# A change to a kernel

A Trainium2 kernel in raw Bass. Each change is traced through the code before it is run; then its result is given, and at the end why.

## The inputs

From the reference program:

~~~python
kernel_name = 'mk_hybrid_d1_jaxref_r8_e00b52'
~~~

The reference program's inputs, by name, type and shape:

~~~text
L0_attn_a_x: float32 [8, 512, 128]
L0_attn_a_w_qkv: float32 [3072, 128]
L0_attn_a_w_fproj: float32 [64, 32]
L0_attn_a_b_fproj: float32 [64]
L0_attn_a_w_out: float32 [128, 1024]
L0_attn_a_b_out: float32 [128]
L0_attn_b_wq: float32 [128, 128]
L0_attn_b_bq: float32 [128]
L0_attn_b_wk: float32 [128, 128]
L0_attn_b_bk: float32 [128]
L0_attn_b_wv: float32 [128, 128]
L0_attn_b_bv: float32 [128]
L0_attn_b_wo: float32 [128, 128]
L0_attn_b_bo: float32 [128]
L0_ffn_w1: float32 [512, 128]
L0_ffn_b1: float32 [512]
L0_ffn_w2: float32 [128, 512]
L0_ffn_b2: float32 [128]
~~~

## The kernel

This version passes the check below. Parts that the changes do not touch are left out, as marked.

~~~python
from contextlib import ExitStack
import numpy as np
import concourse.bass as bass
from concourse import mybir
F32 = mybir.dt.float32
F16 = mybir.dt.float16
ALU = mybir.AluOpType
ACT = mybir.ActivationFunctionType
AX = mybir.AxisListType
P = 128
BATCH, SEQ, DIM = 8, 512, 128
TOKENS = BATCH * SEQ
TILES = TOKENS // P
BLOCK = 512
TPB = BLOCK // P
BLOCKS = TOKENS // BLOCK
EPS = 1e-5
WSCALE = 64.0
A_HEADS, A_HEAD = 16, 64
A_INNER = A_HEADS * A_HEAD
A_PAIRS = A_HEADS // 2
# ... lines 22 to 24 left out
B_HEADS, B_HEAD, CHUNK = 16, 8, 128
CHUNKS = SEQ // CHUNK
B_GROUPS = B_HEADS // 4
B_SCALE = float(B_HEAD) ** -0.5
HIDDEN = 512
HT = HIDDEN // P
def at_least(eng, sem, value):
    if not isinstance(value, int) or value > 0:
        eng.wait_ge(sem, value)
# ... lines 34 to 36 left out
    def sb(self, name, shape, dt):
        return self.ctx.enter_context(self.nc.sbuf_tensor(f"{self.tag}_{name}", shape, dt))
    def ps(self, name, shape):
        return self.ctx.enter_context(self.nc.psum_tensor(f"{self.tag}_{name}", shape, F32))
    def sem(self, name):
        return self.ctx.enter_context(self.nc.semaphore(f"{self.tag}_{name}"))
class Norm:
    def __init__(self, s, ident, minus_half, bank):
        self.ident, self.minus_half, self.bank = ident, minus_half, bank
# ... lines 46 to 61 left out
        half, st = DIM // 2, self.stats
# ... lines 63 to 96 left out
def three_products(pe, out, stat_hi, stat_lo, mov_hi, mov_lo, first=True, last=True):
    pe.matmul(out, stat_hi, mov_hi, start=first, stop=False)
    pe.matmul(out, stat_hi, mov_lo, start=False, stop=False)
    return pe.matmul(out, stat_lo, mov_hi, start=False, stop=last)
def prepare(nc, d, x_all, ident, minus_half, wa, wf, wb):
    SLICE = 5 * A_INNER // BLOCKS
# ... lines 103 to 140 left out
        done = s.sem("done")
# ... lines 142 to 189 left out
            dve.tensor_reduce(wf["alpha1"][:], w1_raw[:], AX.X, ALU.add,
                              apply_absolute_value=True).then_inc(alpha1_sum, 1)
# ... lines 192 to 197 left out
            dve.tensor_scalar(wf["alpha1"][:], wf["alpha1"][:], 1.0 / DIM, None, ALU.mult).then_inc(done, 1)
# ... lines 199 to 253 left out
def attention_a(nc, x_all, ident, wa):
# ... lines 255 to 257 left out
    HQ = 2
    HEADCOLS = A_HEAD + 1
    Q_COPIES, K_COPIES = 8, 4
    with ExitStack() as ctx:
# ... lines 262 to 270 left out
        v_hi = s.sb("v_hi", [P, 2, TPB, 2, HEADCOLS], F16)
        v_lo = s.sb("v_lo", [P, 2, TPB, 2, A_HEAD], F16)
# ... lines 273 to 276 left out
        inv_sum = s.sb("inv_sum", [P, 2, HQ], F32)
        heads_out = s.sb("heads_out", [P, 2, TPB, P], F32)
# ... lines 279 to 282 left out
        pv = s.ps("pv", [P, 4, P])
        side = s.ps("side", [P, SEQ])
# ... lines 285 to 290 left out
        pv_ready = s.sem("pv_ready")
        inv_ready = s.sem("inv_ready")
        pv_taken = s.sem("pv_taken")
        side_ready = s.sem("side_ready")
# ... lines 295 to 335 left out
        def is_last(g, steps=1):
            return isinstance(g, int) and g >= STEPS - steps
        def is_first(g):
            return isinstance(g, int) and g == 0
# ... lines 340 to 375 left out
            def project_v(n):
                w = bass.ds(n % A_PAIRS * P, P)
                for t in range(TPB):
                    x = bass.ds(n // A_PAIRS * SEQ + t * P, P)
                    done = three_products(pe, side[:, t * P:(t + 1) * P], xt_hi[:, x], xt_lo[:, x],
                                          w_hi[:, V, w], w_lo[:, V, w])
                done.then_inc(side_ready, 1)
# ... lines 383 to 515 left out
            def value_full(n, count):
                act.wait_ge(side_ready, count + 1)
                at_least(act, v_split, n)
                act.activation(v_full[:], side[:], ACT.Copy, scale=1.0 / WSCALE).then_inc(v_copied, 1)
            def value_hi(n, par):
                act.wait_ge(v_copied, n + 1)
                at_least(act, pv_ready, 4 * n - 4)
                act.activation(v_hi[:, par, :, :, 0:A_HEAD], v_full[:].rearrange("p (t h c) -> p t h c", t=TPB, h=2),
                               ACT.Copy).then_inc(v_hi_ready, 1)
# ... lines 525 to 556 left out
        def _(pool):
# ... lines 558 to 568 left out
            def value_lo(n, par):
                pool.wait_ge(v_hi_ready, n + 1)
                pool.tensor_tensor(v_lo[:, par, :, :, :].rearrange("p t h c -> p (t h) c"),
                                   v_full[:].rearrange("p (a c) -> p a c", c=A_HEAD),
                                   v_hi[:, par, :, :, 0:A_HEAD].rearrange("p t h c -> p (t h) c"),
                                   ALU.subtract).then_inc(v_split, 1)
# ... lines 575 to 586 left out
            def ahead():
# ... lines 588 to 595 left out
        def _(dve):
# ... lines 597 to 605 left out
            def normalise(g, par, u):
                h, half = u // 2, u % 2
# ... lines 608 to 621 left out
            def add_out(p, count, before):
                dve.wait_ge(side_ready, count + 1)
                dve.wait_ge(side_taken, before)
                x4 = x_all[:, bass.ds(p // A_PAIRS * TPB, TPB), :].rearrange("p t c -> p (t c)")
# ... lines 626 to 652 left out
            def ahead():
# ... lines 654 to 664 left out
def feed_forward(nc, x_all, ident, minus_half, w, tag):
    with ExitStack() as ctx:
# ... lines 667 to 669 left out
        hidden = s.sb("hidden", [P, 2, HT, BLOCK], F32)
        hidden_hi = s.sb("hidden_hi", [P, 2, HT, BLOCK], F16)
        hidden_lo = s.sb("hidden_lo", [P, 2, HT, BLOCK], F16)
        scaled = s.sb("scaled", [P, TPB, DIM], F32)
        turn_bank = s.ps("turn_bank", [P, BLOCK])
        up = s.ps("up", [P, HT, BLOCK])
        down = s.ps("down", [P, TPB, DIM])
# ... lines 677 to 683 stand in the diff
        scaled_ready = s.sem("scaled_ready")
        summed = s.sem("summed")
        def x_block(n):
# ... lines 687 to 695 left out
        def has(n):
            return not isinstance(n, int) or n < BLOCKS
        block = ctx.enter_context(nc.Block())
        @block.tensor
        def _(pe):
            def expand(n, par):
                pe.wait_ge(norm.xt_ready, n + 1)
                for j in range(HT):
                    if not (isinstance(n, int) and n == 0):
                        pe.wait_ge(gelu_ready, HT * n - HT + j + 1)
                    hid = slice(j * P, (j + 1) * P)
                    pe.matmul(up[:, j, :], w["sign1"][:, hid], xt_hi[:, par, :], start=True, stop=False)
                    pe.matmul(up[:, j, :], w["sign1"][:, hid], xt_lo[:, par, :], start=False,
                              stop=True).then_inc(up_ready, 1)
            def contract(n, par):
                pe.wait_ge(hidden_split, HT * n + HT)
                pe.wait_ge(down_free, n + 1)
                for t in range(TPB):
                    tok = slice(t * P, (t + 1) * P)
                    for j in range(HT):
                        pe.matmul(down[:, t, :], hidden_hi[:, par, j, tok], w["sign2"][:, j, :], start=(j == 0),
                                  stop=False)
                        mm = pe.matmul(down[:, t, :], hidden_lo[:, par, j, tok], w["sign2"][:, j, :], start=False,
                                       stop=(j == HT - 1))
                mm.then_inc(down_ready, 1)
            def step(n, par):
                if has(n + 1):
                    expand(n + 1, 1 - par)
# ... lines 724 to 743 stand in the diff
                if has(n + 2):
                    norm.act_hi(act, n + 2, xt_hi[:, par, :])
            norm.act_hi(act, 0, xt_hi[:, 0, :])
            norm.act_hi(act, 1, xt_hi[:, 1, :])
            activate(0, 0)
            steps(act, step)
        @block.gpsimd
# ... lines 751 to 757 stand in the diff
                if has(n + 4):
                    norm.pool_rstd(pool, n + 4)
                if has(n + 1):
# ... lines 761 to 764 left out
            steps(pool, step)
        @block.vector
        def _(dve):
# ... lines 768 to 784 stand in the diff
                    norm.dve_apply(dve, n + 3, x_block(n + 3))
                if has(n + 4):
                    norm.dve_moments(dve, n + 4, x_block(n + 4))
                combine(n)
            dve.sem_inc(down_free, 1)
            dve.sem_inc(summed, 1)
            norm.dve_moments(dve, 0, x_block(0))
            for n in range(3):
                norm.dve_apply(dve, n, x_block(n))
# ... lines 794 to 799 stand in the diff
    UNITS = 2 * CHUNKS
# ... lines 801 to 808 stand in the diff
        xt_hi = s.sb("xt_hi", [P, SEQ], F16)
        xt_lo = s.sb("xt_lo", [P, SEQ], F16)
        xm = s.sb("xm", [P, CHUNKS], F32)
        xm_hi = s.sb("xm_hi", [P, CHUNKS], F16)
        xm_lo = s.sb("xm_lo", [P, CHUNKS], F16)
        full = s.sb("full", [P, B_GROUPS, SEQ], F32)
        lower = s.sb("lower", [P, B_GROUPS, SEQ], F16)
        q_stack = s.sb("q_stack", [P, 2, B_GROUPS, SEQ], F16)
        k_stack = s.sb("k_stack", [P, B_GROUPS, SEQ], F16)
        k_heads = s.sb("k_heads", [P, 2, B_GROUPS, 4, SEQ], F16)
        km_full = s.sb("km_full", [P, B_GROUPS, CHUNKS], F32)
# ... lines 820 to 823 left out
        v_hi = s.sb("v_hi", [P, 2, CHUNKS, B_HEADS, VC], F16)
        v_lo = s.sb("v_lo", [P, 2, CHUNKS, B_HEADS, B_HEAD], F16)
        vm_full = s.sb("vm_full", [INTER, DIM], F32)
# ... lines 827 to 832 left out
        inter_inv = s.sb("inter_inv", [P, INTER], F32)
        inter_probs = s.sb("inter_probs", [P, CHUNKS + 1, INTER], F32)
        at_hi = s.sb("at_hi", [INTER, SEQ], F16)
        at_lo = s.sb("at_lo", [INTER, SEQ], F16)
        inter_out = s.sb("inter_out", [P, 2, CHUNKS, DIM], F32)
        neg_max = s.sb("neg_max", [P, 2, UH], F32)
        probs = s.sb("probs", [P, 2, UH, CHUNK], F32)
# ... lines 840 to 854 stand in the diff
        scores_ready = s.sem("scores_ready")
        max_ready = s.sem("max_ready")
        exp_ready = s.sem("exp_ready")
# ... lines 858 to 860 left out
        pv_ready = s.sem("pv_ready")
        inv_ready = s.sem("inv_ready")
        intra_ready = s.sem("intra_ready")
        out_ready = s.sem("out_ready")
# ... lines 865 to 874 left out
        inter_steps = s.sem("inter_steps")
        inter_exp_ready = s.sem("inter_exp_ready")
        at_hi_ready = s.sem("at_hi_ready")
# ... lines 878 to 900 stand in the diff
            return isinstance(b, int) and b == SEQS - 1
        def is_first(b):
            return isinstance(b, int) and b == 0
        def run(eng, ahead, step, tail):
            ahead()
            step(0, 0)
            with eng.Fori(0, (SEQS - 4) // 2) as i:
# ... lines 908 to 920 left out
        def _(pe):
            def bank_free(n, item):
                _, by_dve, by_act = uses(n, item)
                at_least(pe, dve_took, by_dve)
                at_least(pe, act_took, by_act)
            def turn_x(n):
                bank_free(n, "xt")
                pe.wait_ge(norm.normed_ready, TPB * n + TPB)
                for t in range(TPB):
                    mm = pe.transpose(side[:, t * P:(t + 1) * P], norm.normed[:, t, :], ident[:])
                mm.then_inc(side_ready, 1)
            def project(name, g, n):
                bank_free(n, f"{name}{g}")
                rows = slice(g * P, (g + 1) * P)
# ... lines 935 to 947 stand in the diff
                    tok = slice(c * P, (c + 1) * P)
                    mm = three_products(pe, side[:, tok], xt_hi[:, tok], xt_lo[:, tok], w["v_hi"][:], w["v_lo"][:])
                mm.then_inc(side_ready, 1)
            def inter_scores(n, par):
                bank_free(n, "si")
                pe.wait_ge(stack_ready, 8 * n + 8)
                pe.wait_ge(km_steps, 6 * n + 6)
                for c in range(CHUNKS):
                    for g in range(B_GROUPS):
                        at = (c * B_GROUPS + g) * 16
                        mm = pe.matmul(side[:, at:at + 16], q_stack[:, par, g, c * P:(c + 1) * P],
# ... lines 959 to 972 stand in the diff
                pe.wait_ge(inter_steps, 5 * n + 5)
                for c in range(CHUNKS):
                    mm = pe.transpose(side[:, c * P:(c + 1) * P],
                                      inter_probs[:, c:c + 2, :].rearrange("p c i -> p (c i)"), ident[:])
                mm.then_inc(side_ready, 1)
            def inter_product(n):
                bank_free(n, "io")
                pe.wait_ge(vm_steps, 2 * n + 2)
                for c in range(CHUNKS):
                    tok = slice(c * P, (c + 1) * P)
                    mm = three_products(pe, side[:, tok], at_hi[:, tok], at_lo[:, tok], vm_hi[:], vm_lo[:])
# ... lines 984 to 990 stand in the diff
            def project_out(p):
                bank_free(p, "op")
                for c in range(CHUNKS):
                    tok = slice(c * P, (c + 1) * P)
                    mm = three_products(pe, side[:, tok], ot_hi[:, tok], ot_lo[:, tok], w["o_hi"][:], w["o_lo"][:])
                mm.then_inc(side_ready, 1)
            def score(b, par, u):
                c, half = u // 2, u % 2
# ... lines 999 to 1002 left out
                for j in range(2):
                    g = 2 * half + j
                    mm = pe.matmul(scores[:, u % 2, 4 * j:4 * j + 4, :], q_stack[:, par, g, c * P:(c + 1) * P],
                                   k_heads[:, par, g, :, c * P:(c + 1) * P], start=True, stop=True)
                mm.then_inc(scores_ready, 1)
            def turn(b, u):
                pe.wait_ge(exp_ready, UH * (UNITS * b + u + 1))
                at_least(pe, pt_split, UNITS * b + u)
                for h in range(UH):
                    mm = pe.transpose(pt[:, h, :], probs[:, u % 2, h, :], ident[:])
                mm.then_inc(pt_ready, 1)
            def values(b, par, u):
                c, half = u // 2, u % 2
                if u == 0:
                    pe.wait_ge(v_split, b + 1)
                pe.wait_ge(pt_split, UNITS * b + u + 1)
                at_least(pe, intra_ready, UNITS * b + u)
                for h in range(UH):
                    hh = UH * half + h
                    p_hi, p_lo = pt_hi[:, u % 2, h, :], pt_lo[:, u % 2, h, :]
                    pe.matmul(pv[:, h, 0:VC], p_hi, v_hi[:, par, c, hh, :], start=True, stop=False)
                    pe.matmul(pv[:, h, 0:B_HEAD], p_hi, v_lo[:, par, c, hh, :], start=False, stop=False)
                    mm = pe.matmul(pv[:, h, 0:VC], p_lo, v_hi[:, par, c, hh, :], start=False, stop=True)
                mm.then_inc(pv_ready, 1)
            def step(b, par):
                nxt = 1 - par
# ... lines 1029 to 1043 stand in the diff
                    if not (is_last(b) and u >= UNITS - 2):
                        score(b2, par if u < UNITS - 2 else nxt, u2)
                    if not is_last(b):
# ... lines 1047 to 1058 stand in the diff
                    for g in range(B_GROUPS):
                        project(name, g, 0)
                key_means(0)
# ... lines 1062 to 1069 stand in the diff
                values(SEQS - 1, 1, UNITS - 1)
                turn_out(SEQS - 1, 1)
                project_out(SEQS - 1)
            run(pe, ahead, step, tail)
        @block.scalar
        def _(act):
            def x_hi(n):
                act.wait_ge(side_ready, all_of(n, "xt") + 1)
                act.activation(xt_hi[:], side[:], ACT.Copy).then_inc(norm.hi_ready, 1)
            def biased(name, g, n):
                i = g + (0 if name == "k" else B_GROUPS)
                act.wait_ge(side_ready, all_of(n, f"{name}{g}") + 1)
                at_least(act, stack_ready, 8 * n + i - 3)
                act.activation(full[:, g, :], side[:], ACT.Identity, bias=w[f"bias_{name}"][:, g:g + 1],
                               scale=(1.0 if name == "k" else B_SCALE) / WSCALE).then_inc(act_took, 1)
            def inter_exps(n):
                act.wait_ge(inter_steps, 5 * n + 2)
                act.activation(inter_exp[:], inter[:], ACT.Exp).then_inc(inter_exp_ready, 1)
            def inter_hi(n):
                act.wait_ge(side_ready, all_of(n, "at") + 1)
                act.activation(at_hi[:], side[0:INTER, :], ACT.Copy).then_inc(at_hi_ready, 1)
            def inter_copy(n, par):
                act.wait_ge(side_ready, all_of(n, "io") + 1)
                act.activation(inter_out[:, par, :, :].rearrange("p c f -> p (c f)"), side[:],
                               ACT.Copy).then_inc(act_took, 1)
# ... lines 1095 to 1097 left out
            def value_hi(n, par):
                act.wait_ge(dve_took, uses(n, "v")[1] + 1)
                at_least(act, pv_ready, UNITS * (n - 1))
                act.activation(v_hi[:, par, :, :, 0:B_HEAD],
                               v_full[:].rearrange("p c (h e) -> p c h e", h=B_HEADS),
                               ACT.Copy).then_inc(v_hi_ready, 1)
            def exps(b, u):
                act.wait_ge(max_ready, UNITS * b + u + 1)
                at_least(act, pt_ready, UNITS * b + u - 1)
                for h in range(UH):
                    act.activation(probs[:, u % 2, h, :], scores[:, u % 2, h, :], ACT.Exp,
                                   bias=neg_max[:, u % 2, h:h + 1]).then_inc(exp_ready, 1)
            def probs_hi(b, u):
                act.wait_ge(pt_ready, UNITS * b + u + 1)
                at_least(act, pv_ready, UNITS * b + u - 1)
                act.activation(pt_hi[:, u % 2, :, :], pt[:], ACT.Copy).then_inc(pt_hi_ready, 1)
            def step(b, par):
                nxt = 1 - par
                n = b + 1
                none = lambda: None
# ... lines 1118 to 1127 stand in the diff
                        exps(*unit_after(b, u, 1))
                    if not is_last(b):
# ... lines 1130 to 1137 stand in the diff
                for name in ("k", "q"):
                    for g in range(B_GROUPS):
# ... lines 1140 to 1147 stand in the diff
        def _(pool):
            def add_bias(n):
                pool.wait_ge(norm.normed_ready, TPB * n + TPB)
                x4 = x_block(n)
                pool.tensor_tensor(x4, x4, w["bias_o"][:].unsqueeze(1).to_broadcast([P, TPB, DIM]),
                                   ALU.add).then_inc(bias_added, 1)
            def stack_k(g, n):
                pool.wait_ge(k_lower_ready, B_GROUPS * n + g + 1)
                at_least(pool, k_heads_ready, 4 * n)
                pool.tensor_tensor(k_stack[:, g, :], full[:, g, :], lower[:, g, :], ALU.subtract).then_inc(stack_ready, 1)
            def stack_q(g, n, par):
                pool.wait_ge(act_took, uses(n, f"q{g}")[2] + 1)
                pool.tensor_tensor(lower[:, g, :], full[:, g, :], w["lower_rows"][:, 1:2].to_broadcast([P, SEQ]),
                                   ALU.mult).then_inc(q_lower_ready, 1)
                pool.wait_ge(q_lower_ready, B_GROUPS * n + g + 1)
# ... lines 1163 to 1175 left out
            def ahead():
# ... lines 1177 to 1185 left out
        def _(dve):
            def x_lo_and_sums(n):
                dve.wait_ge(norm.hi_ready, n + 1)
                dve.tensor_tensor(xt_lo[:], side[:], xt_hi[:], ALU.subtract).then_inc(norm.xt_ready, 1)
                dve.tensor_reduce(xm[:], side[:].rearrange("p (c t) -> p c t", c=CHUNKS), AX.X,
                                  ALU.add).then_inc(dve_took, 1)
            def x_means(n):
                dve.wait_ge(dve_took, uses(n, "xt")[1] + 1)
                dve.tensor_scalar(xm_hi[:], xm[:], 1.0 / CHUNK, None, ALU.mult).then_inc(xm_split, 1)
# ... lines 1195 to 1197 left out
            def lower_k(g, n):
                dve.wait_ge(act_took, uses(n, f"k{g}")[2] + 1)
                dve.tensor_scalar(lower[:, g, :], full[:, g, :], w["lower_rows"][:, 0:1], None,
                                  ALU.mult).then_inc(k_lower_ready, 1)
            def heads_of_k(n, par, heads):
                dve.wait_ge(stack_ready, 8 * n + B_GROUPS)
                if not is_first(n):
                    at_least(dve, scores_ready, UNITS * (n - 1))
                for r in heads:
# ... lines 1207 to 1219 stand in the diff
                dve.tensor_tensor(flat(km_stack), flat(km_full), flat(km_lower), ALU.subtract).then_inc(km_steps, 1)
                dve.wait_ge(km_steps, 6 * n + 2)
                for r in range(4):
                    dve.tensor_scalar(km_heads[:, :, r, :], km_stack[:], w["head_rows"][:, r:r + 1], None,
                                      ALU.mult).then_inc(km_steps, 1)
            def value_full(n):
                dve.wait_ge(side_ready, all_of(n, "v") + 1)
                if not is_first(n):
                    dve.wait_ge(v_split, n)
                dve.scalar_tensor_tensor(out=v_full[:], in0=side[:].rearrange("p (c f) -> p c f", c=CHUNKS),
                                         scalar=1.0 / WSCALE,
                                         in1=w["bias_v"][:].unsqueeze(1).to_broadcast([P, CHUNKS, DIM]),
                                         op0=ALU.mult, op1=ALU.add).then_inc(dve_took, 1)
            def value_lo(n, par):
                dve.wait_ge(v_hi_ready, n + 1)
                dve.tensor_tensor(v_lo[:, par, :, :, :].rearrange("p c h e -> p (c h) e"),
                                  v_full[:].rearrange("p c (h e) -> p (c h) e", h=B_HEADS),
                                  v_hi[:, par, :, :, 0:B_HEAD].rearrange("p c h e -> p (c h) e"),
                                  ALU.subtract).then_inc(v_split, 1)
            def inter_shift(n):
                dve.wait_ge(side_ready, all_of(n, "si") + 1)
                quads = lambda t: t[:].rearrange("p (i j) -> p i j", j=CHUNKS)
                if not is_first(n):
                    dve.wait_ge(inter_exp_ready, n)
                dve.tensor_tensor(inter[:], side[:, 0:CHUNKS * INTER], w["causal"][:], ALU.add).then_inc(dve_took, 1)
                dve.wait_ge(dve_took, uses(n, "si")[1] + 1)
                dve.tensor_reduce(inter_max[:], quads(inter), AX.X, ALU.max).then_inc(inter_steps, 1)
                dve.wait_ge(inter_steps, 5 * n + 1)
                dve.tensor_tensor(quads(inter), quads(inter),
                                  inter_max[:].unsqueeze(2).to_broadcast([P, INTER, CHUNKS]),
                                  ALU.subtract).then_inc(inter_steps, 1)
            def inter_normalise(n):
                quads = lambda t: t[:].rearrange("p (i j) -> p i j", j=CHUNKS)
                dve.wait_ge(inter_exp_ready, n + 1)
                dve.tensor_reduce(inter_sum[:], quads(inter_exp), AX.X, ALU.add).then_inc(inter_steps, 1)
                dve.wait_ge(inter_steps, 5 * n + 3)
                dve.reciprocal(inter_inv[:], inter_sum[:]).then_inc(inter_steps, 1)
                dve.wait_ge(inter_steps, 5 * n + 4)
                dve.tensor_tensor(inter_probs[:, 0:CHUNKS, :].rearrange("p c (i j) -> p (c i) j", j=CHUNKS), quads(inter_exp),
# ... lines 1259 to 1269 stand in the diff
            def inter_lo(n):
                dve.wait_ge(at_hi_ready, n + 1)
                dve.tensor_tensor(at_lo[:], side[0:INTER, :], at_hi[:], ALU.subtract).then_inc(dve_took, 1)
            def out_lo(p):
                dve.wait_ge(ot_hi_ready, p + 1)
                dve.tensor_tensor(ot_lo[:], side[:], ot_hi[:], ALU.subtract).then_inc(dve_took, 1)
            def add_out(p):
                dve.wait_ge(side_ready, all_of(p, "op") + 1)
                dve.wait_ge(bias_added, p + 1)
                x4 = x_block(p)
                dve.scalar_tensor_tensor(out=x4, in0=side[:].rearrange("p (t f) -> p t f", t=TPB),
                                         scalar=1.0 / WSCALE, in1=x4, op0=ALU.mult, op1=ALU.add).then_inc(dve_took, 1)
            def maxima(b, u):
                dve.wait_ge(scores_ready, UNITS * b + u + 1)
# ... lines 1284 to 1286 left out
            def probs_lo(b, u):
                dve.wait_ge(pt_hi_ready, UNITS * b + u + 1)
                dve.tensor_tensor(pt_lo[:, u % 2, :, :], pt[:], pt_hi[:, u % 2, :, :],
                                  ALU.subtract).then_inc(pt_split, 1)
            def normalise(b, par, u):
                c, half = u // 2, u % 2
# ... lines 1293 to 1321 stand in the diff
                        early[u]()
                    b2, u2 = unit_after(b, u, 2)
                    if not (is_last(b) and u >= UNITS - 2):
                        maxima(b2, u2)
                    if u == 7 and not is_first(b):
                        add_out(b - 1)
                    if not is_last(b):
                        late[u]()
                    if u > 0:
# ... lines 1331 to 1340 stand in the diff
                dve.memset(inter_probs[:, CHUNKS, :], 0.0).then_inc(ones_set, 1)
                norm.dve_moments(dve, 0, x_block(0))
                norm.dve_apply(dve, 0, x_block(0))
# ... lines 1344 to 1346 left out
                for g in range(B_GROUPS):
                    lower_k(g, 0)
                norm.dve_apply(dve, 1, x_block(1))
                heads_of_k(0, 0, range(4))
                means_of_k(0)
                value_full(0)
# ... lines 1353 to 1364 stand in the diff
def program(nc, d, out):
    with ExitStack() as ctx:
        s = Space(nc, ctx, "m")
# ... lines 1368 to 1370 left out
        INTER = B_HEADS * CHUNKS
        wf = {"sign1": s.sb("sign1", [P, HIDDEN], F16), "sign2": s.sb("sign2", [P, HT, DIM], F16),
              "alpha1": s.sb("alpha1", [P, HT], F32), "alpha2": s.sb("alpha2", [P, DIM], F32),
              "b1": s.sb("b1", [P, HT], F32), "b2": s.sb("b2", [P, DIM], F32)}
        wb = {"k_hi": s.sb("k_hi", [P, HIDDEN], F16), "k_lo": s.sb("k_lo", [P, HIDDEN], F16),
              "q_hi": s.sb("q_hi", [P, HIDDEN], F16), "q_lo": s.sb("q_lo", [P, HIDDEN], F16),
              "v_hi": s.sb("v_hi", [P, DIM], F16), "v_lo": s.sb("v_lo", [P, DIM], F16),
              "o_hi": s.sb("o_hi", [P, DIM], F16), "o_lo": s.sb("o_lo", [P, DIM], F16),
              "bias_k": s.sb("bias_k", [P, B_GROUPS], F32), "bias_q": s.sb("bias_q", [P, B_GROUPS], F32),
              "bias_v": s.sb("bias_v", [P, DIM], F32), "bias_o": s.sb("bias_o", [P, DIM], F32),
              "lower_rows": s.sb("lower_rows", [P, 2], F32), "head_rows": s.sb("head_rows", [P, 4], F32),
              "mean_select": s.sb("mean_select", [P, CHUNKS, INTER], F16),
              "causal": s.sb("causal", [P, CHUNKS * INTER], F32),
              "own_head": s.sb("own_head", [INTER, DIM], F32)}
# ... lines 1385 to 1402 left out
def layouts(a):
# ... lines 1404 to 1408 left out
    kinds = [wq, wq[:, order], wk, wk[:, order], wv]
# ... lines 1410 to 1464 left out
~~~

## The check

Each version is built for the chip and then run in the instruction-level simulator with its race detector on. The run must end, and the outputs must be finite and agree with the reference within bounds. A version can fail by a data race, a semaphore race, a deadlock, NaN or inf, wrong values, a read of memory that it has not written, or a refusal by the build. The simulator fills memory that was never written with NaN and refuses most reads of bytes that still belong to an earlier tile.

## Change 1, to the kernel above

~~~diff
--- before.py
+++ after.py
@@ -677,7 +677,8 @@
         norm = Norm(s, ident, minus_half, turn_bank)
         up_ready = s.sem("up_ready")
         gelu_ready = s.sem("gelu_ready")
-        hidden_hi_ready = s.sem("hidden_hi_ready")
+        hi_by_scalar = s.sem("hi_by_scalar")
+        hi_by_vector = s.sem("hi_by_vector")
         hidden_split = s.sem("hidden_split")
         down_ready = s.sem("down_ready")
         down_free = s.sem("down_free")
@@ -724,20 +725,28 @@
                 if has(n + 2):
                     norm.pe_turn(pe, n + 2)
                 contract(n, par)
+            pe.sem_inc(down_ready, 1)
             norm.pe_turn(pe, 0)
             expand(0, 0)
             norm.pe_turn(pe, 1)
             steps(pe, step)
         @block.scalar
         def _(act):
+            def gelu(n, par, j):
+                act.wait_ge(up_ready, HT * n + j + 1)
+                act.activation(hidden[:, par, j, :], up[:, j, :], ACT.Gelu, bias=w["b1"][:, j:j + 1],
+                               scale=w["alpha1"][:, j:j + 1]).then_inc(gelu_ready, 1)
+            def upper(n, par, j):
+                act.wait_ge(gelu_ready, HT * n + j + 1)
+                act.activation(hidden_hi[:, par, j, :], hidden[:, par, j, :], ACT.Copy).then_inc(hi_by_scalar, 1)
             def activate(n, par):
-                at_least(act, down_free, n)
-                for j in range(HT):
-                    act.wait_ge(up_ready, HT * n + j + 1)
-                    act.activation(hidden[:, par, j, :], up[:, j, :], ACT.Gelu, bias=w["b1"][:, j:j + 1],
-                                   scale=w["alpha1"][:, j:j + 1]).then_inc(gelu_ready, 1)
-                    act.wait_ge(gelu_ready, HT * n + j + 1)
-                    act.activation(hidden_hi[:, par, j, :], hidden[:, par, j, :], ACT.Copy).then_inc(hidden_hi_ready, 1)
+                at_least(act, down_ready, n)
+                gelu(n, par, 0)
+                gelu(n, par, 1)
+                upper(n, par, 0)
+                gelu(n, par, 2)
+                upper(n, par, 1)
+                gelu(n, par, 3)
             def step(n, par):
                 if has(n + 1):
                     activate(n + 1, 1 - par)
@@ -751,7 +760,10 @@
         def _(pool):
             def split(n, par):
                 for j in range(HT):
-                    pool.wait_ge(hidden_hi_ready, HT * n + j + 1)
+                    if j < 2:
+                        pool.wait_ge(hi_by_scalar, 2 * n + j + 1)
+                    else:
+                        pool.wait_ge(hi_by_vector, 2 * n + j - 1)
                     pool.tensor_tensor(hidden_lo[:, par, j, :], hidden[:, par, j, :], hidden_hi[:, par, j, :],
                                        ALU.subtract).then_inc(hidden_split, 1)
             def step(n, par):
@@ -768,17 +780,23 @@
             def combine(n):
                 x4 = x_block(n)
                 dve.wait_ge(summed, n + 1)
-                dve.wait_ge(down_ready, n + 1)
+                dve.tensor_tensor(x4, x4, w["b2"][:].unsqueeze(1).to_broadcast([P, TPB, DIM]),
+                                  ALU.add).then_inc(scaled_ready, 1)
+                dve.wait_ge(down_ready, n + 2)
                 dve.tensor_tensor(scaled[:], down[:], w["alpha2"][:].unsqueeze(1).to_broadcast([P, TPB, DIM]),
                                   ALU.mult).then_inc(down_free, 1)
-                dve.tensor_tensor(x4, x4, w["b2"][:].unsqueeze(1).to_broadcast([P, TPB, DIM]),
-                                  ALU.add).then_inc(scaled_ready, 1)
                 dve.wait_ge(down_free, n + 2)
                 dve.wait_ge(scaled_ready, n + 1)
                 dve.tensor_tensor(x4, x4, scaled[:], ALU.add).then_inc(summed, 1)
+            def upper(n, par):
+                for j in (2, 3):
+                    dve.wait_ge(gelu_ready, HT * n + j + 1)
+                    dve.tensor_copy(hidden_hi[:, par, j, :], hidden[:, par, j, :]).then_inc(hi_by_vector, 1)
             def lower(n, par):
                 norm.dve_lo(dve, n, xt_hi[:, par, :], xt_lo[:, par, :])
             def step(n, par):
+                if has(n + 1):
+                    upper(n + 1, 1 - par)
                 if has(n + 2):
                     lower(n + 2, par)
                 if has(n + 3):
@@ -794,6 +812,7 @@
                 norm.dve_moments(dve, n + 1, x_block(n + 1))
                 if n < 2:
                     lower(n, n)
+            upper(0, 0)
             steps(dve, step)
 def attention_b(nc, x_all, ident, minus_half, w):
     SEQS = BATCH
@@ -801,8 +820,9 @@
     UH = B_HEADS // 2
     VC = B_HEAD + 1
     INTER = B_HEADS * CHUNKS
-    SIDE = ("xt", "k0", "k1", "k2", "k3", "q0", "q1", "q2", "q3", "km", "v", "si", "vm", "ot", "op", "at", "io")
+    SIDE = ("xt", "k0", "k1", "k2", "k3", "q0", "q1", "q2", "q3", "v", "at", "si", "io", "ot", "op")
     ACT_TAKES = ("k0", "k1", "k2", "k3", "q0", "q1", "q2", "q3", "io")
+    OWN = ("at", "io")
     OUTPUT = ("ot", "op")
     with ExitStack() as ctx:
         s = Space(nc, ctx, "b")
@@ -840,15 +860,19 @@
         pt_hi = s.sb("pt_hi", [P, 2, UH, CHUNK], F16)
         pt_lo = s.sb("pt_lo", [P, 2, UH, CHUNK], F16)
         inv_sum = s.sb("inv_sum", [P, UH], F32)
-        intra_out = s.sb("intra_out", [P, UH, B_HEAD], F32)
         heads_out = s.sb("heads_out", [P, 2, CHUNKS, DIM], F32)
         ot_hi = s.sb("ot_hi", [P, SEQ], F16)
         ot_lo = s.sb("ot_lo", [P, SEQ], F16)
         scores = s.ps("scores", [P, 2, UH, CHUNK])
         pt = s.ps("pt", [P, UH, CHUNK])
-        pv = s.ps("pv", [P, UH, 64])
+        small = s.ps("small", [P, SEQ])
+        pv = small[:, 0:UH * VC].rearrange("p (h e) -> p h e", h=UH)
+        k_means = small[:, 128:128 + B_GROUPS * CHUNKS]
+        v_means = small[0:INTER, 256:256 + DIM]
         side = s.ps("side", [P, SEQ])
         norm = Norm(s, ident, minus_half, side)
+        means_ready = s.sem("means_ready")
+        means_taken = s.sem("means_taken")
         side_ready = s.sem("side_ready")
         dve_took = s.sem("dve_took")
         act_took = s.sem("act_took")
@@ -878,23 +902,16 @@
         ot_hi_ready = s.sem("ot_hi_ready")
         bias_added = s.sem("bias_added")
         ones_set = s.sem("ones_set")
-        def uses(n_or_b, item):
-            t = n_or_b + 1 if item in OUTPUT else n_or_b
-            short = [i for i in SIDE if i not in OUTPUT]
+        def uses(n, item):
             kinds = lambda items: (len(items), sum(i not in ACT_TAKES for i in items), sum(i in ACT_TAKES for i in items))
+            ahead = [i for i in SIDE if i not in OUTPUT + OWN]
+            first = [i for i in SIDE if i not in OUTPUT]
+            t = n + (2 if item in OUTPUT else 1 if item in OWN else 0)
             if not isinstance(t, int):
-                before, per = kinds(SIDE[:SIDE.index(item)]), kinds(SIDE)
-                ahead = kinds(short)
-                t_ = n_or_b + 2 if item in OUTPUT else n_or_b
-                return tuple(2 * a + p * (t_ - 2) + x for a, p, x in zip(ahead, per, before))
-            t_ = n_or_b + 2 if item in OUTPUT else n_or_b
-            if t_ < 2:
-                done = short * t_ + short[:short.index(item)]
-            elif t_ < SEQS:
-                done = short * 2 + list(SIDE) * (t_ - 2) + list(SIDE[:SIDE.index(item)])
-            else:
-                done = short * 2 + list(SIDE) * (SEQS - 2) + list(OUTPUT) * (t_ - SEQS) + list(OUTPUT[:OUTPUT.index(item)])
-            return kinds(done)
+                start, per = kinds(ahead + first + list(SIDE[:SIDE.index(item)])), kinds(SIDE)
+                return tuple(p * (t - 2) + x for p, x in zip(per, start))
+            parts = [ahead, first] + [list(SIDE)] * (SEQS - 2) + [[*OWN, *OUTPUT], list(OUTPUT)]
+            return kinds([i for part in parts[:t] for i in part] + parts[t][:parts[t].index(item)])
         def all_of(n_or_b, item):
             return uses(n_or_b, item)[0]
         def is_last(b):
@@ -935,13 +952,13 @@
                 three_products(pe, side[:], w[f"{name}_hi"][:, rows], w[f"{name}_lo"][:, rows], xt_hi[:],
                                xt_lo[:]).then_inc(side_ready, 1)
             def key_means(n):
-                bank_free(n, "km")
+                at_least(pe, intra_ready, UNITS * (n - 1) + 3)
                 pe.wait_ge(xm_split, 2 * n + 2)
                 for g in range(B_GROUPS):
                     rows = slice(g * P, (g + 1) * P)
-                    mm = three_products(pe, side[:, g * CHUNKS:(g + 1) * CHUNKS], w["k_hi"][:, rows],
+                    mm = three_products(pe, k_means[:, g * CHUNKS:(g + 1) * CHUNKS], w["k_hi"][:, rows],
                                         w["k_lo"][:, rows], xm_hi[:], xm_lo[:])
-                mm.then_inc(side_ready, 1)
+                mm.then_inc(means_ready, 1)
             def project_v(n):
                 bank_free(n, "v")
                 for c in range(CHUNKS):
@@ -959,14 +976,15 @@
                                        km_heads[:, g, :, :], start=True, stop=True)
                 mm.then_inc(side_ready, 1)
             def value_means(n, par):
-                bank_free(n, "vm")
+                at_least(pe, intra_ready, UNITS * (n - 1) + 6)
+                pe.wait_ge(means_taken, 2 * n + 1)
                 pe.wait_ge(v_split, n + 1)
                 for c in range(CHUNKS):
-                    pe.matmul(side[0:INTER, 0:DIM], w["mean_select"][:, c, :], v_hi[:, par, c, :, 0:B_HEAD],
+                    pe.matmul(v_means, w["mean_select"][:, c, :], v_hi[:, par, c, :, 0:B_HEAD],
                               start=(c == 0), stop=False)
-                    mm = pe.matmul(side[0:INTER, 0:DIM], w["mean_select"][:, c, :], v_lo[:, par, c, :, :],
+                    mm = pe.matmul(v_means, w["mean_select"][:, c, :], v_lo[:, par, c, :, :],
                                    start=False, stop=(c == CHUNKS - 1))
-                mm.then_inc(side_ready, 1)
+                mm.then_inc(means_ready, 1)
             def turn_inter(n):
                 bank_free(n, "at")
                 pe.wait_ge(ones_set, 2)
@@ -984,7 +1002,7 @@
                 mm.then_inc(side_ready, 1)
             def turn_out(p, par):
                 bank_free(p, "ot")
-                pe.wait_ge(out_ready, UNITS * p + UNITS)
+                pe.wait_ge(out_ready, p + 1)
                 for c in range(CHUNKS):
                     mm = pe.transpose(side[:, c * P:(c + 1) * P], heads_out[:, par, c, :], ident[:])
                 mm.then_inc(side_ready, 1)
@@ -1029,15 +1047,19 @@
                 none = lambda: None
                 first_of = (lambda: turn_x(b + 1), lambda: project("k", 1, b + 1), lambda: project("k", 3, b + 1),
                             lambda: project("q", 1, b + 1), lambda: project("q", 3, b + 1),
-                            lambda: project_v(b + 1), lambda: value_means(b + 1, nxt), none)
+                            none, none, none)
                 second_of = (lambda: project("k", 0, b + 1), lambda: project("k", 2, b + 1),
                              lambda: project("q", 0, b + 1), lambda: project("q", 2, b + 1),
-                             lambda: key_means(b + 1), lambda: inter_scores(b + 1, nxt), none,
-                             lambda: turn_inter(b + 1))
+                             lambda: project_v(b + 1), lambda: inter_scores(b + 1, nxt), none,
+                             lambda: value_means(b + 1, nxt))
                 for u in range(UNITS):
                     turn(b, u)
                     if not is_last(b):
                         first_of[u]()
+                    if u == 5:
+                        turn_inter(b)
+                    if u == 6:
+                        inter_product(b)
                     if u == 7 and not is_first(b):
                         project_out(b - 1)
                     b2, u2 = unit_after(b, u, 2)
@@ -1047,12 +1069,14 @@
                         second_of[u]()
                     if u == 6 and not is_first(b):
                         turn_out(b - 1, nxt)
+                    if u == 1 and is_first(b):
+                        pe.wait_ge(means_taken, 2)
+                    if u == 4 and not is_last(b):
+                        key_means(b + 1)
                     if u > 0:
                         values(b, par, u - 1)
                     elif not is_first(b):
                         values(b - 1, nxt, UNITS - 1)
-                if not is_last(b):
-                    inter_product(b + 1)
             def ahead():
                 turn_x(0)
                 for name in ("k", "q"):
@@ -1062,8 +1086,6 @@
                 project_v(0)
                 inter_scores(0, 0)
                 value_means(0, 0)
-                turn_inter(0)
-                inter_product(0)
                 score(0, 0, 0)
                 score(0, 0, 1)
             def tail():
@@ -1118,10 +1140,14 @@
                 early = (lambda: x_hi(n), lambda: biased("k", 1, n), lambda: biased("k", 3, n),
                          lambda: biased("q", 1, n), lambda: biased("q", 3, n), none, none, none)
                 late = (lambda: biased("k", 0, n), lambda: biased("k", 2, n), lambda: biased("q", 0, n),
-                        lambda: biased("q", 2, n), none, lambda: value_hi(n, nxt), lambda: inter_exps(n),
-                        lambda: inter_hi(n))
+                        lambda: biased("q", 2, n), none, lambda: value_hi(n, nxt), none,
+                        lambda: inter_exps(n))
                 for u in range(UNITS):
                     probs_hi(b, u)
+                    if u == 5:
+                        inter_hi(b)
+                    if u == 6:
+                        inter_copy(b, par)
                     if not is_last(b):
                         early[u]()
                     if not (is_last(b) and u == UNITS - 1):
@@ -1130,8 +1156,6 @@
                         late[u]()
                     if u == 6 and not is_first(b):
                         out_hi(b - 1)
-                if not is_last(b):
-                    inter_copy(n, nxt)
             def ahead():
                 act.wait_ge(ones_set, 1)
                 x_hi(0)
@@ -1140,8 +1164,6 @@
                         biased(name, g, 0)
                 value_hi(0, 0)
                 inter_exps(0)
-                inter_hi(0)
-                inter_copy(0, 0)
                 exps(0, 0)
             run(act, ahead, step, lambda: out_hi(SEQS - 1))
         @block.gpsimd
@@ -1207,13 +1229,14 @@
                     dve.tensor_scalar(k_heads[:, par, :, r, :], k_stack[:], w["head_rows"][:, r:r + 1], None,
                                       ALU.mult).then_inc(k_heads_ready, 1)
             def means_of_k(n):
-                dve.wait_ge(side_ready, all_of(n, "km") + 1)
+                dve.wait_ge(means_ready, 2 * n + 1)
+                at_least(dve, pv_ready, UNITS * (n - 1) + 4)
                 flat = lambda t: t[:].rearrange("p g c -> p (g c)")
-                dve.scalar_tensor_tensor(out=km_full[:], in0=side[:, 0:B_GROUPS * CHUNKS].rearrange(
+                dve.scalar_tensor_tensor(out=km_full[:], in0=k_means.rearrange(
                     "p (g c) -> p g c", g=B_GROUPS), scalar=1.0 / WSCALE,
                     in1=w["bias_k"][:].unsqueeze(2).to_broadcast([P, B_GROUPS, CHUNKS]), op0=ALU.mult,
-                    op1=ALU.add).then_inc(dve_took, 1)
-                dve.wait_ge(dve_took, uses(n, "km")[1] + 1)
+                    op1=ALU.add).then_inc(means_taken, 1)
+                dve.wait_ge(means_taken, 2 * n + 1)
                 dve.tensor_scalar(flat(km_lower), flat(km_full), w["lower_rows"][:, 0:1], None,
                                   ALU.mult).then_inc(km_steps, 1)
                 dve.wait_ge(km_steps, 6 * n + 1)
@@ -1259,11 +1282,12 @@
                                   inter_inv[:].unsqueeze(2).to_broadcast([P, INTER, CHUNKS]),
                                   ALU.mult).then_inc(inter_steps, 1)
             def means_of_v(n):
-                dve.wait_ge(side_ready, all_of(n, "vm") + 1)
+                dve.wait_ge(means_ready, 2 * n + 2)
+                at_least(dve, pv_ready, UNITS * (n - 1) + 7)
                 if not is_first(n):
                     dve.wait_ge(act_took, uses(n - 1, "io")[2] + 1)
-                dve.tensor_tensor(vm_full[:], side[0:INTER, 0:DIM], w["own_head"][:], ALU.mult).then_inc(dve_took, 1)
-                dve.wait_ge(dve_took, uses(n, "vm")[1] + 1)
+                dve.tensor_tensor(vm_full[:], v_means, w["own_head"][:], ALU.mult).then_inc(means_taken, 1)
+                dve.wait_ge(means_taken, 2 * n + 2)
                 dve.tensor_copy(vm_hi[:], vm_full[:]).then_inc(vm_steps, 1)
                 dve.wait_ge(vm_steps, 2 * n + 1)
                 dve.tensor_tensor(vm_lo[:], vm_full[:], vm_hi[:], ALU.subtract).then_inc(vm_steps, 1)
@@ -1293,29 +1317,32 @@
                 dve.wait_ge(pv_ready, UNITS * b + u + 1)
                 dve.reciprocal(inv_sum[:], pv[:, :, B_HEAD]).then_inc(inv_ready, 1)
                 dve.wait_ge(inv_ready, UNITS * b + u + 1)
-                dve.tensor_tensor(intra_out[:], pv[:, :, 0:B_HEAD], inv_sum[:].unsqueeze(2).to_broadcast([P, UH, B_HEAD]),
+                cols = slice(half * UH * B_HEAD, (half + 1) * UH * B_HEAD)
+                dve.tensor_tensor(heads_out[:, par, c, cols].rearrange("p (h e) -> p h e", h=UH), pv[:, :, 0:B_HEAD],
+                                  inv_sum[:].unsqueeze(2).to_broadcast([P, UH, B_HEAD]),
                                   ALU.mult).then_inc(intra_ready, 1)
-                dve.wait_ge(intra_ready, UNITS * b + u + 1)
-                if u == 0:
-                    dve.wait_ge(act_took, uses(b, "io")[2] + 1)
-                cols = slice(half * UH * B_HEAD, (half + 1) * UH * B_HEAD)
-                dve.tensor_tensor(heads_out[:, par, c, cols], intra_out[:].rearrange("p h e -> p (h e)"),
-                                  inter_out[:, par, c, cols], ALU.add).then_inc(out_ready, 1)
+            def add_inter(p, par):
+                dve.wait_ge(intra_ready, UNITS * p + UNITS)
+                dve.wait_ge(act_took, uses(p, "io")[2] + 1)
+                dve.tensor_tensor(heads_out[:, par, :, :], heads_out[:, par, :, :], inter_out[:, par, :, :],
+                                  ALU.add).then_inc(out_ready, 1)
             def step(b, par):
                 nxt, n = 1 - par, b + 1
                 none = lambda: None
-                early = (none, lambda: lower_k(0, n), lambda: lower_k(2, n), none, none, lambda: value_full(n), none,
-                         none)
+                early = (none, lambda: lower_k(0, n), lambda: lower_k(2, n), none, none, none, none, none)
                 late = (none, lambda: lower_k(1, n), lambda: lower_k(3, n), lambda: heads_of_k(n, nxt, (0, 1, 2)),
                         lambda: (means_of_k(n), heads_of_k(n, nxt, (3,))),
-                        lambda: (value_lo(n, nxt), inter_shift(n)), lambda: means_of_v(n),
-                        lambda: (inter_normalise(n), inter_lo(n)))
+                        lambda: inter_shift(n), lambda: value_lo(n, nxt), lambda: means_of_v(n))
                 for u in range(UNITS):
                     if u == 7 and not is_first(b):
                         out_lo(b - 1)
                     if u == 0 and not is_last(b):
                         x_lo_and_sums(n)
+                    if u == 5 and not is_last(b):
+                        value_full(n)
                     probs_lo(b, u)
+                    if u == 5:
+                        inter_lo(b)
                     if u == 0 and not is_last(b):
                         x_means(n)
                     if not is_last(b):
@@ -1331,10 +1358,14 @@
                         normalise(b, par, u - 1)
                     elif not is_first(b):
                         normalise(b - 1, nxt, UNITS - 1)
+                    if u == 0:
+                        inter_normalise(b)
+                    if u == 1 and not is_first(b):
+                        add_inter(b - 1, nxt)
                     if not (isinstance(b, int) and b >= SEQS - 2):
                         if u == 1:
                             norm.dve_moments(dve, b + 2, x_block(b + 2))
-                        if u == 4:
+                        if u == 6:
                             norm.dve_apply(dve, b + 2, x_block(b + 2))
             def ahead():
                 dve.memset(v_hi[:], 1.0).then_inc(ones_set, 1)
@@ -1353,12 +1384,11 @@
                 value_lo(0, 0)
                 inter_shift(0)
                 means_of_v(0)
-                inter_normalise(0)
-                inter_lo(0)
                 maxima(0, 0)
                 maxima(0, 1)
             def tail():
                 normalise(SEQS - 1, 1, UNITS - 1)
+                add_inter(SEQS - 1, 1)
                 out_lo(SEQS - 1)
                 add_out(SEQS - 1)
             run(dve, ahead, step, tail)
~~~

### Trace

1. The diff in order.
 - feed_forward semaphores: `hidden_hi_ready` splits into `hi_by_scalar` and `hi_by_vector`; `down_ready` gets a `pe.sem_inc(down_ready, 1)`.
 - ScalarE: `gelu`/`upper` interleaved, slices 2 and 3 of `hidden_hi` moved to VectorE; `down_free` wait becomes `down_ready`.
 - Pool `split`: new waits. VectorE `combine`: b2 add moved ahead; `upper` added.
 - attention_b: `SIDE` loses km and vm and is reordered, `OWN` is added, `uses` rewritten; `intra_out` goes; PSUM `pv` [P,8,64] becomes `small` with `pv`, `k_means`, `v_means`; `means_ready`, `means_taken` added.
 - PE, ACT and DVE schedules of attention_b move "at", "io", means, `add_inter`, `value_full`, `dve_apply`.

2. Feed-forward semaphores. `down_ready` starts with 1 from PE's own `sem_inc`, then one per `contract`, so `combine(n)` waiting n+2 means contract n is done. The `sem_inc` is issued on the same queue before all contracts. Could a contract's increment and the sequencer increment meet a wait in different orders? `activate(1)` waits `down_ready` 1, which is met by `sem_inc` alone; the contract increment comes after `expand(0)` waits and much later work. `down_free` used this same form on VectorE. Contract 0 needs `hidden_split` 4, which needs `up_ready`, which `expand(0,0)` gives after the `sem_inc` was passed. Ordered.

3. ScalarE overwrite of `hidden[par]`. `activate(n)` waits `down_ready >= n`, which is contract n-2 complete. Contract n-2 waited `hidden_split` 4(n-2)+4, so Pool finished reading `hidden` and `hidden_hi` of n-2. VectorE reads of slices 2, 3 of n-2 precede those Pool reads through `hi_by_vector`. PE reads of `hidden_hi[par]` are finished too. VectorE `upper(n)` waits `gelu_ready` 4n+3, whose gelu sits after the `down_ready` wait, so that order is carried.

4. `gelu_ready` counts: ScalarE alone increments, in order, and `upper(n,0)` waits 4n+1, `upper(n,1)` 4n+2. `expand(n)` waits HT*n-4+j+1, gelu j of n-1 done. Pool: scalar 2n+1, 2n+2; vector j=2 gives 2n+1, j=3 gives 2n+2. Counts match. Does `hidden_lo[par]` have its overwrite guard? Split n follows `upper(n)`, which follows contract n-2.

5. Cycle in feed_forward? VectorE step n starts with `upper(n+1)`, needing gelu n+1, needing `expand(n+1)` and `down_ready` n+1, contract n-1. Contract n-1 needs `down_free` n, which combine n-2 gives (1 initial + n-1 combines). Combine n-2 precedes on VectorE. `expand(n+1)` needs `xt_ready` n+2, made by `lower(n+1)` in step n-1. At n=0 `upper(1)` needs `xt` 1: `lower(1,1)` is in the prologue. `upper(0,0)` needs gelu(0). No cycle. ACT's `act_hi(n+2)` follows `activate(n+1)`, before VectorE's `lower(n+2)`.

6. `combine`: the b2 add reads x after `summed` n+1, and the last add waits both. `scaled` overwritten by n+1 after `summed` n+2. Closed.

7. `uses`, by hand. SIDE has 15: ahead = 11 (xt,k×4,q×4,v,si), first = 13, full 15. Part 0: `ahead`, items of batch 0 in order xt,k0..q3,v,si. Part 1 (step 0): xt..v, at, si, io. Parts 2..7 full (SEQS-2 = 6), part 8: at, io, ot, op; part 9: ot, op. Step b is part b+1. "at" of n is t=n+1, "ot" of p is t=p+2. Step 7 is t=8: at(7), io(7), ot(6), op(6). Tail t=9: ot(7), op(7).
 PE order in step b: u0 turn_x, k0; u1 k1,k2; u2 k3,q0; u3 q1,q2; u4 q3, then `project_v`; u5 first none, `turn_inter(b)`, second `inter_scores`; u6 `inter_product(b)`, `turn_out(b-1)`; u7 `project_out(b-1)`. That is xt,k,q,v,at,si,io,ot,op. It matches SIDE. Order in the last step is at, io, ot, op. It matches.
 Symbolic: start = 11+13+before, plus 15(t-2). For t=2 concrete: 24+before. Same.

8. `bank_free` for each item waits for all takes before it. Takers on VectorE, one `dve_took` each: xt, v, at (`inter_lo`), si (`inter_shift`), ot (`out_lo`), op (`add_out`). VectorE order in a step: xt at u0, v at u5 before `probs_lo`, at after `probs_lo(5)`, si in late[5], ot at u7 before `probs_lo(7)`, op later in u7. It matches SIDE. ACT takes: k, q, io; `inter_copy` at u6. Matches. "at" is also read by ACT `inter_hi`, and `inter_lo` waits for it. "xt" likewise.

9. Deadlock check around u5 of step b. PE: turn(5), turn_inter(b) needs `dve_took` through v(b+1), i.e. VectorE `value_full(n)` at u5 before `probs_lo(5)`, which needs `side_ready` of v from PE u4. Fine, given `value_full` also waits `v_split` n: `value_lo(n-1)` ran in late[6] of the previous step. `turn_inter` waits `inter_steps` 5b+5: `inter_normalise(b)` at u0 of step b on VectorE, needing `inter_exp_ready` b+1, from ACT `inter_exps(b)` late[7] of step b-1, needing `inter_steps` 5b+2 from `inter_shift(b)`. Fine. VectorE `probs_lo(5)` needs `pt_hi_ready`, from ACT probs_hi(5) on PE's turn(5), which precedes. Then `inter_hi` then `inter_lo`. PE `inter_scores(b+1)` needs the "at" take plus `stack_ready` 8n+8 and `km_steps` 6n+6, from `means_of_k(n)` late[4]. ACT u5: value_hi late needs `dve_took` v+1: given. ACT u6 `inter_copy(b)` needs PE `inter_product(b)` at u6, which needs `dve_took` through si: VectorE late[5].

10. The same point for `vm_steps`: `inter_product(b)` waits 2b+2, from `means_of_v(b)` in late[7] of step b-1. It waits `means_ready` 2b+2, PE second[7], and `act_took` of io(b-1), ACT u6 of step b-1. `value_means(n)` waits `v_split` n+1: VectorE late[6], after ACT value_hi. Is VectorE's late[7] reached before PE must wait on it? PE at u7 waits `intra_ready` 8b+6 and `means_taken` 2n+1; the first is normalise(b,5), run in VectorE u6. Available. Good.

11. Overwriting `at_hi`, which the inter product reads. ACT `inter_hi(b)` writes `at_hi` after "at" of b arrived on `side_ready`; PE completed `inter_product(b-1)` earlier in order. `at_lo` is written after `at_hi_ready`. `vm_hi`/`vm_lo` rewrites for n wait io(n-1) copied. `inter_probs` is rewritten by `inter_normalise(b)` at u0; its reader is `turn_inter(b-1)`, finished before `inter_lo(b-1)` on VectorE saw `at_hi_ready`. `inter_exp` rewritten by ACT `inter_exps(n)` after `inter_steps` 5n+2, behind `inter_normalise(b)`'s product in VectorE order, with 5b+5 < 5n+2. `inter` rewritten waits `inter_exp_ready` n. Closed.

12. `inter_out[par]`, two buffers: `inter_copy(b,par)` overwrites what `add_inter(b-2)` read in step b-1 at u1. ACT at u6 of step b has waited on `side_ready` for io(b), whose `bank_free` took VectorE's si of step b, far after. Closed. `heads_out[:, par]`: `normalise(b,par,0)` at u1 of step b overwrites what `turn_out(b-2)` read at u6 of step b-1; VectorE `out_lo(b-2)` at u7 of that step waited on `ot_hi_ready`. Closed. `add_inter(b-1)` waits `intra_ready` 8b, after normalise(b-1,7) at u0, and `turn_out` waits `out_ready` b. Add in place, same pattern on both sides; legal.

13. The shared bank `small`: pv is 72 columns, k_means 128..143, v_means 256..383 on 64 partitions. 512 fp32, one bank. PE writes and VectorE reads in one bank must be ordered, not just by bytes; the Trainium skill's PSUM page says a different address in the same bank and quadrant still collides. `key_means(b+1)` at u4 waits `intra_ready` 8b+3: normalise(b,2). VectorE's last pv read before that is normalise(b,2), u3. PE issues key_means then values(3). VectorE `means_of_k` waits `pv_ready` 8b+4: values(3) done. But values(3) waits `intra_ready` 8b+3. PE then issues values(4) at u5, which needs `intra_ready` 8b+4, normalise(b,3), which VectorE runs at u4 after the late[4] `means_of_k`. So its read is before values(4). Ordered.

14. `value_means(b+1)` at u7 waits `intra_ready` 8b+6: normalise(b,5). PE values(6) follows with the wait 8b+6. `means_of_v` waits `pv_ready` 8b+7, values(6), then reads; values(7) needs `intra_ready` 8b+7, normalise(b,6), after it. Ordered. In-flight values(5) at u6 were before normalise(5).

15. First batch. `at_least(pe, intra_ready, -5)` is skipped; key_means(0), value_means(0) in `ahead`. `value_means` waits `means_taken` 1. The first pv write: PE u=1, `pe.wait_ge(means_taken, 2)` before values(0,0,0). At u0, is_first writes none. Good. VectorE: `means_of_k(0)` waits `means_ready` 1 with PE idle on the bank until `means_taken`; `means_of_v(0)` waits 2. pv is read by ACT? No line shows it.

16. has_written bits. `start=True` in key_means clears the whole bank's bits; pv groups each close before the next start, with columns disjoint: p_hi writes 9 columns with start, p_hi·v_lo adds on 8, p_lo adds on 9. No group is open across another. v_means accumulates over c with no interleave. Data of k_means survives the clearing by values(3), as only bits clear. v_means likewise.

17. Heads of `k_heads`: unchanged. `dve_apply(b+2)` moved from u4 to u6: it writes `norm.normed`, read by turn_x(b+1) at u0, long done, and Pool `add_bias` waits on `normed_ready`. `turn_x(b+2)` is at u0 of the next step. Pool `stack_q` steps wait `act_took uses(n,"q")`, consistent. `add_bias` placement on Pool is left out; it writes x after `normed_ready`, and `add_out(b-1)` waits it.

18. `value_lo` moved to late[6] and value_hi at ACT late[5]: `value_lo` waits `v_hi_ready` n+1. `v_lo[nxt]` was read by values(b-1,·,7) at PE u0 of step b; `v_hi` waits `pv_ready` 8b, and v_lo follows it. values(b+1, u=0) waits `v_split` b+2. Closed. `value_full` at u5 precedes `probs_lo(5)`, and its `v_full` rewrite waits v_split n; ACT's read of it also precedes that split.

19. Tail: `normalise`, `add_inter(7,1)` waits `intra_ready` 64, io(7); PE `turn_out(7)` waits `out_ready` 8, `bank_free` t=9 counts op(6). In step 7 VectorE: inter_normalise(7) u0, inter_lo u5, out_lo(6) and add_out(6) at u7. PE `inter_product(7)` needs dve takes through at(7): part 8 index gives it. ACT `inter_copy(7)` at u6. Fine.

20. Weighing. The riskiest new access is the sharing of the `small` bank between PE's means and values and VectorE's reads; `at_least(dve, pv_ready, UNITS * (n - 1) + 4)` and `+ 7`, with `intra_ready` waits on PE, close it. Operands are legal: VectorE reads one PSUM tensor each, v_means starts at partition 0. Left over are the omitted Pool and norm lines. The forecast is a pass.

Verdict before the run: it passes the check (chance of passing: 84 in 100).

### Result

The version passed the check.

## Why change 1 passed

A near version failed with a data race:

~~~text
PsumBankConflict: PSUM bank conflict (core 0): DVE READ(b_small) and the earlier PE WRITE(b_small) both use PSUM bank 6, partitions 0-31, and nothing orders them: the earlier instruction is PE instruction #12394 and engine DVE is only synchronized with PE instructions through #12382.
Prior Instruction I-4250 :  PE Matmult out=[dt.float32@b_small_set+140:[[512, 128], [1, 4]]] in=[dt.float16@b_xm_hi_set:[[4, 128], [1, 4]], dt.float16@m_k_lo_set+384:[[512, 128], [1, 128]]] start_tensor_calc=False stop_tensor_calc=True tile_size=(128, 128) tile_position=(0, 0)  update:S[b_means_ready]++1
[cut]
~~~

From that version to this one (the hunks that bear on the fault; 7 others are left out):

~~~diff
--- before.py
+++ after.py
@@ -934,5 +953,5 @@
                                xt_lo[:]).then_inc(side_ready, 1)
             def key_means(n):
-                at_least(pe, means_taken, 2 * n)
+                at_least(pe, intra_ready, UNITS * (n - 1) + 3)
                 pe.wait_ge(xm_split, 2 * n + 2)
                 for g in range(B_GROUPS):
@@ -958,4 +977,5 @@
                 mm.then_inc(side_ready, 1)
             def value_means(n, par):
+                at_least(pe, intra_ready, UNITS * (n - 1) + 6)
                 pe.wait_ge(means_taken, 2 * n + 1)
                 pe.wait_ge(v_split, n + 1)
@@ -1050,10 +1070,12 @@
                     if u == 6 and not is_first(b):
                         turn_out(b - 1, nxt)
+                    if u == 1 and is_first(b):
+                        pe.wait_ge(means_taken, 2)
+                    if u == 4 and not is_last(b):
+                        key_means(b + 1)
                     if u > 0:
                         values(b, par, u - 1)
                     elif not is_first(b):
                         values(b - 1, nxt, UNITS - 1)
-                    if u == 3 and not is_last(b):
-                        key_means(b + 1)
             def ahead():
                 turn_x(0)
@@ -1209,4 +1231,5 @@
             def means_of_k(n):
                 dve.wait_ge(means_ready, 2 * n + 1)
+                at_least(dve, pv_ready, UNITS * (n - 1) + 4)
                 flat = lambda t: t[:].rearrange("p g c -> p (g c)")
                 dve.scalar_tensor_tensor(out=km_full[:], in0=k_means.rearrange(
@@ -1261,4 +1284,5 @@
             def means_of_v(n):
                 dve.wait_ge(means_ready, 2 * n + 2)
+                at_least(dve, pv_ready, UNITS * (n - 1) + 7)
                 if not is_first(n):
                     dve.wait_ge(act_took, uses(n - 1, "io")[2] + 1)
~~~

The easiest place to break is the new tensor `small`. It puts `pv`, `k_means` and `v_means` in one PSUM bank, so PE writes and VectorE reads must be ordered even where their columns differ. The Trainium skill's PSUM page states that rule, and the message enforces it.

In this version `key_means(b + 1)` first waits `at_least(pe, intra_ready, UNITS * (n - 1) + 3)`, so `normalise(b, par, 2)` has finished reading `pv`. Then `values(b, par, 3)` writes, and `means_of_k` waits for `pv_ready` 8b+4 before it reads. `values(b, par, 4)` needs `intra_ready` 8b+4, which comes after that read. The waits with `+ 6` and `+ 7` do the same for `value_means`. In batch 0, `pe.wait_ge(means_taken, 2)` holds back the first `values`.

Besides `xm_split`, the near version's `key_means` waited only for `means_taken` 2n, and PE issued `key_means` at u == 3 after `values(b, par, 2)`. Its message names PE #12394, the last key-means matmul, which carries `b_means_ready`, while DVE was synchronized only through #12382. The gap of 12 equals the 4 × 3 matmuls of `key_means`. The DVE read is therefore likely one of `pv` in `normalise(b, par, 2)`, ordered after `values` but not after `key_means`; the message does not name its source line.

On a chip. No chip run of this version is shown, and a pass in the simulator leaves that open.

The trace in hindsight. The forecast was right. Step 13 decided it: it treated the bank, not the columns, as the thing to order, and its values 8b+3 and 8b+4 recount correctly. Step 14 does the same with 8b+6 and 8b+7, and step 15 covers batch 0. Step 17 leans on the left-out body of `Norm` and on left-out Pool placement, as step 20 admits; the pass settles those doubts for the simulator only. Step 20 names the `pv_ready` waits and the `intra_ready` waits together; the near version's message concerns the PE side, where `intra_ready` does the ordering.

To carry over. When several small PSUM results are packed into one bank, check every PE write to that bank against every VectorE read of it in both directions, for all tenants and for the first batch, even where their columns are disjoint.
